# A change to a kernel

A Trainium2 kernel in Tile. Each change is traced through the code before it is run; then its result is given, and at the end why.

## The inputs

From the reference program:

~~~python
kernel_name = 'mk_cond_resid_d1_seqx_r2_c37050'
_drawn_inputs = setup_inputs
def setup_inputs(seed: int=0):
    np.random.seed(seed)
    _w = jnp.asarray
    def _rec_inputs():
        import jax
        import jax.numpy as jnp
        _rk = jax.random.key(seed)
        x = 7.22e-05 + 1 * jax.random.normal(jax.random.fold_in(_rk, 1), (8, 512, 1024), jnp.float32)
        _lenS = 512 - jax.random.randint(jax.random.fold_in(_rk, 7), (8,), 0, max(1, 512 // 4) + 1, jnp.int32)
        _lenS2 = 512 - jax.random.randint(jax.random.fold_in(_rk, 8), (8,), 0, max(1, 512 // 4) + 1, jnp.int32)
        cond_2048 = jax.random.bernoulli(jax.random.fold_in(_rk, 11), 0.5063, (8, 1024)).astype(jnp.float32)
        return (x, cond_2048)
    x, cond_2048 = _rec_inputs()
    def _L0_cond_setup():
        import jax, jax.numpy as jnp
        import numpy as np
        NH = 8
        NEG = -1e+30
        key = jax.random.key(seed)
        k1, k2, k3, k4 = jax.random.split(key, 4)
        B, D, T = (4, 512, 1024)
        x = jax.random.normal(k1, (B, D, T), dtype=jnp.float32)
        mask = jax.random.randint(k2, (B, T), 0, 2).astype(jnp.float32)
        lim = float(np.sqrt(6.0 / (D + D)))
        Wq = jax.random.uniform(k3, (D, D), dtype=jnp.float32, minval=-lim, maxval=lim)
        Wo = jax.random.uniform(k4, (D, D), dtype=jnp.float32, minval=-lim, maxval=lim)
        return {'x': x, 'mask': mask, 'Wq': Wq, 'Wo': Wo}
    _L0_cond_all = _L0_cond_setup()
    _L0_cond_in = {k: v for k, v in _L0_cond_all.items() if k in ('Wq', 'Wo')}
    del _L0_cond_all
    return {'x': x, 'cond_2048': cond_2048, 'L0_cond_Wq': _L0_cond_in['Wq'], 'L0_cond_Wo': _L0_cond_in['Wo']}
def setup_inputs(seed=0):
    import zlib
    import numpy as np
    out = dict(_drawn_inputs(seed))
    spreads = {}
    factors = {}
    for name, (base, spread) in spreads.items():
        noise = np.random.default_rng([zlib.crc32(name.encode()), seed]).standard_normal(out[name].shape)
        drawn = base * np.exp(spread * noise) if base else spread * noise
        out[name] = jnp.asarray(drawn.astype(out[name].dtype))
    for name, factor in factors.items():
        out[name] = (out[name] * factor).astype(out[name].dtype)
    return out
~~~

## The kernel

This version passes the check below. Parts that the changes do not touch are left out, as marked.

~~~python
import math
from collections import defaultdict, deque
from contextlib import ExitStack
import concourse.bass as bass
import concourse.tile as tile
from concourse import mybir
from concourse.masks import make_identity
from concourse._compat import with_exitstack
F32 = mybir.dt.float32
I32 = mybir.dt.int32
BF16 = mybir.dt.bfloat16
AF = mybir.ActivationFunctionType
ALU = mybir.AluOpType
AX = mybir.AxisListType
PSUM = bass.MemoryType.PSUM
# ... lines 16 to 19 left out
Q = 32
SHORT = 544
LONG = 576
TINY = 1e-26
@with_exitstack
def attention_of_all_tokens(ctx, tc, x, mask, out, ident, wqT, woT):
    nc = tc.nc
    B, D, T = x.shape
    P = 128
    DK = D // NH
    SCALE = 1.0 / math.sqrt(DK)
    ND = D // P
    NT = T // P
# ... lines 33 to 35 left out
    A = P // Q
    sb = ctx.enter_context(tc.tile_pool(name="gsb", bufs=2))
    ps = ctx.enter_context(tc.tile_pool(name="gps", bufs=2, space=PSUM))
    dr = ctx.enter_context(tc.tile_pool(name="gdr", bufs=2, space=DRAM))
    def bank(name):
        return ps.tile([P, NB], F32, tag="t", name=name, bufs=4)
    xs, cqs, ncs, npens = {}, {}, {}, {}
    def load_batch(b):
        xs[b] = []
        for c in range(ND):
            xt = sb.tile([P, T], F32, tag="x", name=f"x_{b}_{c}", bufs=ND)
# ... lines 47 to 64 left out
    def prep_tasks(b, pr):
        nm = f"{b}_{pr}"
        qT = sb.tile([P, T], F32, tag="qT", name=f"qT_{nm}", bufs=1)
        def project(n):
            cols = slice(n * NB, (n + 1) * NB)
            pq = bank(f"pq_{nm}_{n}")
            for dc in range(ND):
                nc.tensor.matmul(
                    pq,
                    wqT[:, dc, pr * P : (pr + 1) * P],
                    xs[b][dc][:, cols],
                    start=(dc == 0),
                    stop=(dc == ND - 1),
                )
            nc.scalar.copy(qT[:, cols], pq)
            if n < NN - 1:
                return
            for h in range(2):
                rows = slice(h * DK, (h + 1) * DK)
                q2 = sb.tile([P, T], F32, tag="q2", name=f"q2_{nm}_{h}", bufs=3)
                nc.sync.dma_start(q2[0:DK, :], qT[rows, :])
                nc.sync.dma_start(q2[DK:P, 0:NB], qT[rows, NB:T])
                nc.sync.dma_start(q2[DK:P, NB:T], qT[rows, 0:NB])
                k2 = sb.tile([P, NB], F32, tag="k2", name=f"k2_{nm}_{h}", bufs=3)
                nc.gpsimd.tensor_tensor(k2, q2[:, 0:NB], ncs[b], ALU.mult)
                q2s[b, pr, h], k2s[b, pr, h] = q2, k2
# ... lines 91 to 100 left out
        if (b, pr) not in vds:
# ... lines 102 to 109 left out
    es, rs, sums, ris, tes, rbs, cTs, avs = {}, {}, {}, {}, {}, {}, {}, {}
    def scores(u):
        b, pr, h, c = u
        nm = "%d_%d_%d_%d" % u
        q2, k2 = q2s[b, pr, h], k2s[b, pr, h]
        s = ps.tile([P, T], F32, tag="s", name=f"s_{nm}")
        for r in range(2):
            at = (c * P + r * NB) % T
            nc.tensor.matmul(
                s[:, r * NB : (r + 1) * NB],
                q2[r * DK : (r + 1) * DK, at : at + P],
                k2[r * DK : (r + 1) * DK, :],
                start=True,
                stop=True,
            )
        if c == 0:
            sums[b, pr, h] = sb.tile([P, NT], F32, tag="sum", name=f"sum_{nm}")
            rs[b, pr, h] = sb.tile([P, T // Q, NT, Q], F32, tag="r", name=f"r_{nm}")
        e = sb.tile([P, T], F32, tag="e", name=f"e_{nm}", bufs=3)
        least = sb.tile([P, 1], F32, tag="least", name=f"least_{nm}", bufs=4)
        nc.vector.tensor_tensor_reduce(
            e, s, npens[b], cqs[b][:, c : c + 1], BIG, ALU.add, ALU.min, least
        )
        nc.scalar.activation(
            e, e, AF.Exp, bias=least, scale=-1.0, accum_out=sums[b, pr, h][:, c : c + 1]
        )
        es[u] = e
    def turn(u):
        b, pr, h, c = u
        nc.vector.transpose(
            rs[b, pr, h][:, :, c, :], es.pop(u).rearrange("p (b j) -> p b j", j=Q)
        )
# ... lines 142 to 144 left out
    def shares(head):
        b, pr, h = head
        nm = "%d_%d_%d" % head
        ri = ris.pop(head)
        pt = bank(f"pr_{nm}")
# ... lines 150 to 152 left out
        row = dr.tile([NT, P], F32, tag="row", name=f"row_{nm}")
# ... lines 154 to 160 left out
    def attend(head, part):
        b, pr, h = head
        nm = "%d_%d_%d" % head
# ... lines 164 to 180 left out
        rows = slice(h * DK, (h + 1) * DK)
# ... lines 182 to 208 left out
    def output(b, ec, n):
        nm = f"{b}_{ec}_{n}"
# ... lines 211 to 213 left out
        po = bank(f"po_{nm}")
# ... lines 215 to 229 left out
    with tc.manual_schedule():
# ... lines 231 to 236 left out
        last = None
        for i in range(len(heads) + 1):
            head = heads[i] if i < len(heads) else None
            before = heads[i - 1] if i else None
            if head:
                b, pr, h = head
                if h == 0:
                    nxt = order.index((b, pr)) + 1
# ... lines 245 to 249 left out
            for s in range(NT // 2):
                for c in (2 * s, 2 * s + 1):
# ... lines 252 to 257 left out
                    last = (*head, c) if head else None
# ... lines 259 to 271 left out
def attention_of_kept_tokens(ctx, tc, x, mask, wq, wo, out, ident, wqT, woT, verdict, flag):
    nc = tc.nc
    B, D, T = x.shape
    P = 128
    DK = D // NH
    SCALE = 1.0 / math.sqrt(DK)
    ND = D // P
    NT = T // P
    NB = 512
    NN = T // NB
    A = P // Q
    NQ = 4
    G16 = D // Q
    TQ = T // A
    KQ = TQ // Q
# ... lines 287 to 289 left out
    NC = -(-LONG // P)
    LAST = NC - 1
    LP = LAST * P
    W = NC * P
    assert LP < SHORT <= LP + Q and LONG == LP + DK and DK == P // 2
    NK = KH = END = 0
    sizes, places = [], []
    heads = [slice(h * DK, (h + 1) * DK) for h in range(2)]
    def fit_to(n):
        nonlocal NK, KH, END
        NK, KH, END = n, n // 2, n - LP
        assert DK % END == 0
        sizes[:] = [P] * LAST + [END]
        places[:] = [slice(END + c * P, END + (c + 1) * P) for c in range(LAST)] + [slice(0, END)]
    sb = ctx.enter_context(tc.tile_pool(name="fsb", bufs=2))
    ps = ctx.enter_context(tc.tile_pool(name="fps", bufs=2, space=PSUM))
    dr = ctx.enter_context(tc.tile_pool(name="fdr", bufs=2, space=DRAM))
    keep = ctx.enter_context(tc.tile_pool(name="keep", bufs=1))
    within = keep.tile([P, Q], F32, name="within")
    key = keep.tile([P, NC], F32, name="key")
    kept = keep.tile([P, B], F32, name="kept")
    origin = keep.tile([P, NT], I32, name="origin")
    block_origin = keep.tile([P, B, KQ], I32, name="block_origin")
    pads = keep.tile([P, B, NC], F32, name="pads")
    pens = keep.tile([P, B, NC], F32, name="pens")
    blanks = keep.tile([P, B, NC], F32, name="blanks")
    low = keep.tile([P, 2, LAST], F32, name="low")
    lowest = keep.tile([P, Q], F32, name="lowest")
    sums = [keep.tile([P, 2, NC], F32, name=f"sums_{i}") for i in range(2)]
    ris = [keep.tile([P, Q], F32, name=f"ris_{i}") for i in range(2)]
    turned = keep.tile([B * A, KQ, B * A], F32, name="turned")
    tick = keep.tile([1, 1], F32, name="tick")
    seen = {}
    ranks = dr.tile([B * A, TQ], F32, name="ranks", bufs=1)
    rows_of_x = [dr.tile([T + 1, D], F32, name=f"xd_{b}", bufs=1) for b in range(B)]
    def bank(name, tag="t"):
        return ps.tile([P, NB], F32, tag=tag, name=name, bufs=2)
    weights = {}
    xs, xbars, xins, xcs, searches = {}, {}, {}, {}, {}
    stores = [[], []]
    homes_of_x = [keep.tile([P, G16, TQ], F32, name=f"x_{i}") for i in range(XB)]
    for b in range(B):
        xs[b] = homes_of_x[b % XB]
    def by_quarter(t, a):
        return t.rearrange("(g f) (a n) -> a f g n", f=Q, a=A)[a]
    def load_half(b, r):
        cols = slice(r * TQ // 2, (r + 1) * TQ // 2)
        for a in range(A):
# ... lines 338 to 347 stand in the diff
        )
# ... lines 349 to 358 stand in the diff
        if i == 0:
            xbars[b] = sb.tile([P, G16], F32, tag="xbar", name=f"xbar_{b}")
        cols = slice(i * ND, (i + 1) * ND)
        nc.vector.tensor_reduce(xbars[b][:, cols], xs[b][:, cols, :], axis=AX.X, op=ALU.add)
    def place_ranks(b):
        if b:
            rank = sb.tile([P, T], F32, tag="rank", name=f"rank_{b}", bufs=1)
        else:
            rank = ps.tile([P, 2, NB], F32, tag="s", name="rank_0").rearrange("p r n -> p (r n)")
        found = sb.tile([P, NC], F32, tag="found", name=f"found_{b}")
        if b:
            source = sb.tile([P, NC], I32, tag="source", name=f"source_{b}")
        else:
            source = keep.tile([P, NC], I32, name="source_0")
        searches[b] = rank, found, source
    def load_ranks(b, queue=None):
        place_ranks(b)
        (queue or nc.sync).dma_start(
# ... lines 377 to 379 left out
    def search(b, i, by_sign=False):
        rank, found, source = searches[b]
        junk = sb.tile([P, T], BF16, tag="junk", name=f"junk_{b}_{i}", bufs=1)
        col = slice(i, i + 1)
        n = T - i * P
        if by_sign:
# ... lines 386 to 393 left out
            nc.vector.tensor_scalar(
                source[:, col], found[:, col], 0.5, i * P + n / 2, ALU.mult, ALU.add
            )
            return
        nc.vector.tensor_scalar(
            junk[:, :n], rank[:, i * P :], key[:, col], 0.0, ALU.is_le, ALU.add, accum_out=found[:, col]
        )
        nc.vector.tensor_scalar(source[:, col], found[:, col], float(i * P), None, ALU.add)
    def hold(at):
        if at:
            pair, c = at
            nc.gpsimd.tensor_copy(tick, sums[pair[1] % 2][0:1, 0, c : c + 1])
    def gather(b, i, at=None):
        hold(at)
        n = sizes[i]
        if i == 0:
            xins[b] = []
        xin = sb.tile([P, D], F32, tag="xin", name=f"xin_{b}_{i}", bufs=NC)
        nc.gpsimd.indirect_dma_start(
            out=xin[:n, :],
            out_offset=None,
            in_=rows_of_x[b],
            in_offset=bass.IndirectOffsetOnAxis(ap=searches[b][2][:n, i : i + 1], axis=0),
        )
        xins[b].append(xin)
    def place_tokens(b):
        if b not in xcs:
            xcs[b] = sb.tile([P, ND, NK + 1], F32, tag="xc", name=f"xc_{b}", bufs=2)
    def collect(b, i, tag="t", copy=None):
# ... lines 423 to 425 left out
        pt = bank(f"xc_{b}_{i}", tag)
        for d in range(ND):
            nc.tensor.transpose(
                pt[:, d * n : (d + 1) * n], xin[:n, d * P : (d + 1) * P], ident[:n, :n]
            )
        (copy or nc.vector.tensor_copy)(
            xcs[b][:, :, i * P : i * P + n],
            pt[:, : ND * n].rearrange("p (d n) -> p d n", d=ND),
        )
    def put_mean(b):
        place_tokens(b)
        pm = bank(f"mean_{b}")
# ... lines 438 to 441 left out
        nc.vector.tensor_scalar(xcs[b][:, :, NK], pm[:, :ND], 1.0 / T, None, ALU.mult)
    qTs, qms, vs, tops, biases, shares = {}, {}, {}, {}, {}, {}
    def project(pair, hf):
        b, pr = pair
        nm = f"{b}_{pr}"
        if hf == 0:
            qTs[pair] = sb.tile([P, W], F32, tag="qT", name=f"qT_{nm}", bufs=2)
        qT = qTs[pair]
        n = KH + hf
        pq = bank(f"pq_{nm}_{hf}")
        for d in range(ND):
            nc.tensor.matmul(
                pq[:, :n],
                wqT[:, d, pr * P : (pr + 1) * P],
                xcs[b][:, d, hf * KH : hf * KH + n],
                start=(d == 0),
                stop=(d == ND - 1),
            )
        note(nc.scalar.copy(qT[:, hf * KH : (hf + 1) * KH], pq[:, :KH]))
        if hf == 1:
            nc.scalar.copy(
                qT[:, NK:W].rearrange("p (r k) -> p r k", k=END),
                pq[:, KH - END : KH].unsqueeze(1).to_broadcast([P, (W - NK) // END, END]),
            )
            qms[pair] = sb.tile([P, 1], F32, tag="qm", name=f"qm_{nm}", bufs=4)
            nc.vector.tensor_copy(qms[pair], pq[:, KH : KH + 1])
    def turn_values(pair, last):
        nm = "%d_%d" % pair
# ... lines 470 to 473 left out
        at, n = (LAST, 1) if last else (0, LAST)
        pt = bank(f"v_{nm}_{at}")
# ... lines 476 to 483 left out
    def square(pair):
        sq = sb.tile([P, NC, P], F32, tag="sq", name="sq_%d_%d" % pair, bufs=1)
        nc.scalar.activation(sq, vs[pair], AF.Square)
        return sq
    def top_of(pair, sq):
        nm = "%d_%d" % pair
        lengths = sb.tile([P, 2 * NC], F32, tag="len", name=f"len_{nm}")
        nc.vector.tensor_reduce(
# ... lines 492 to 494 left out
            op=ALU.add,
# ... lines 496 to 498 left out
    def bias_of(pair):
        b, pr = pair
        nm = f"{b}_{pr}"
        pt = bank(f"top_{nm}")
        nc.tensor.transpose(pt[:, :P], tops.pop(pair).to_broadcast([P, P]), ident)
        m = sb.tile([P, 1], F32, tag="m", name=f"m_{nm}")
        note(nc.vector.tensor_reduce(m, pt[:, :P], axis=AX.X, op=ALU.max))
        nc.vector.tensor_scalar(m, m, -SCALE, None, ALU.mult)
        biases[pair] = sb.tile([P, NC], F32, tag="bias", name=f"bias_{nm}")
        nc.vector.tensor_scalar(biases[pair], pens[:, b, :], m, None, ALU.add)
    def blank_share(pair):
        b, pr = pair
        nm = f"{b}_{pr}"
        share = sb.tile([P, NC], F32, tag="share", name=f"share_{nm}")
        nc.scalar.activation(share, biases[pair], AF.Exp)
        nc.vector.tensor_tensor(share, share, blanks[:, b, :], ALU.mult)
        nc.vector.tensor_tensor(share, pads[:, b, :], share, ALU.subtract)
        shares[pair] = share
    es, rbs, plain, cTs, avs, begun = {}, {}, {}, {}, {}, set()
    reader = [None, None]
# ... lines 519 to 529 stand in the diff
                    for r in range(2):
                        to = slice(r * DK, (r + 1) * DK)
                        at = c * P + r * DK
                        nc.tensor.matmul(
                            s[h][to, hf, :KH],
                            qT[heads[h], at : at + DK],
                            qT[heads[h], hf * KH : (hf + 1) * KH],
# ... lines 537 to 545 stand in the diff
                    to = slice(hf * DK, (hf + 1) * DK)
                    nc.tensor.matmul(
                        s[to, h, :KH],
                        qT[heads[h], LP : LP + DK],
                        qT[heads[h], hf * KH : (hf + 1) * KH],
# ... lines 551 to 557 stand in the diff
                of[h],
                AF.Exp,
                bias=biases[pair][:, c : c + 1],
                scale=SCALE,
                accum_out=acc[:, h, c : c + 1],
            )
        es[pair, c] = e
    def weigh(pair, c, cross):
        v, e = vs[pair], es[pair, c]
        first = (pair, c) not in begun
        begun.add((pair, c))
        if c == 0 and first:
            avs[pair] = [bank("av_%d_%d_%d" % (*pair, hf), "av") for hf in range(2)]
        for r in range(2):
            rows = slice(r * DK, (r + 1) * DK)
            hf = r ^ cross
            for h in range(2):
                mm = nc.tensor.matmul(
                    avs[pair][hf][heads[h], :KH],
                    v[rows, c, heads[h]],
                    e[rows, h, hf, :] if c < LAST else e[rows, h, :],
                    start=(c == 0 and first),
                    stop=(c == LAST),
                )
                if reader[1]:
                    tc.add_manual_dep(mm.ins, reader[1], behind, reason="other row tiles' banks")
# ... lines 584 to 594 stand in the diff
        weigh(pair, c - 1, cross)
    def place_contexts(pair):
        cTs[pair] = sb.tile([P, NK], F32, tag="cT", name="cT_%d_%d" % pair, bufs=2 * ND - 1)
        return cTs[pair]
    def end_values(pair):
        cT = place_contexts(pair)
        for hf, av in enumerate(avs.pop(pair)):
            nc.scalar.copy(cT[:, hf * KH : (hf + 1) * KH], av[:, :KH])
    def end_values_last(pair):
        cT = place_contexts(pair)
        for hf, av in enumerate(avs.pop(pair)):
            cols = slice(hf * KH, (hf + 1) * KH)
            nc.vector.tensor_tensor(cT[:, cols], av[:, :KH], plain[pair][:, cols], ALU.mult)
        nc.vector.tensor_copy(cT[:, NK - 1 : NK], qms.pop(pair))
    def spread(pair, inv):
        rb = sb.tile([P, W], F32, tag="rb", name="rb_%d_%d" % pair)
        rbs[pair] = rb.rearrange("p (c a j) -> p a c j", a=A, j=Q)
        plain[pair] = rb
        for at, n in ((0, LAST), (LAST, 1)):
            pt = bank("rb_%d_%d" % (pair[1], at))
            for i in range(n):
                for h in range(2):
                    nc.tensor.matmul(
                        pt[h * DK : (h + 1) * DK, i * P : (i + 1) * P],
                        inv[:, h, at + i : at + i + 1].to_broadcast([P, DK]),
                        ident,
# ... lines 621 to 623 left out
            nc.scalar.copy(rb[:, at * P : (at + n) * P], pt[:, : n * P])
    def inverses(pair):
        b, pr = pair
        acc, ri = sums[pr % 2], ris[pr % 2]
        nc.vector.tensor_tensor(
            acc, acc, shares.pop(pair).unsqueeze(1).to_broadcast([P, 2, NC]), ALU.add
# ... lines 630 to 637 left out
        b, pr = pair
# ... lines 639 to 642 left out
        row = dr.tile([P, Q], F32, tag="row", name=f"row_{b}_{pr}")
# ... lines 644 to 649 left out
    def sum_last(pair):
        rb = rbs[pair]
        end = rb[:, 0, LAST, :]
        nc.vector.tensor_tensor(end, end, rb[:, A // 2, LAST, :], ALU.add)
# ... lines 654 to 656 left out
    def contexts(pair):
        sum_last(pair)
        cT, rb = cTs[pair], rbs.pop(pair)
        full = cT[:, :LP].rearrange("p (c a j) -> p a c j", a=A, j=Q)
        nc.vector.tensor_tensor(full, full, rb[:, :, :LAST, :], ALU.mult)
        nc.vector.tensor_tensor(cT[:, LP:], cT[:, LP:], rb[:, 0, LAST, :END], ALU.mult)
        nc.vector.tensor_copy(cT[:, NK - 1 : NK], qms.pop(pair))
    ods, gs, wholes, pos = {}, {}, {}, {}
    def place_outputs(b):
        if b not in ods:
            ods[b] = dr.tile([NK, D], F32, tag="od", name=f"od_{b}")
        return ods[b]
    def output(b, i, k, of=2):
        n = sizes[i]
        parts = P // n
        w = D // parts
        if k == 0:
            pos[b, i] = bank(f"po_{b}_{i}")
        po = pos[b, i]
        for pr in range(k * ND // of, (k + 1) * ND // of):
            for j in range(parts):
                nc.tensor.matmul(
                    po[j * n : (j + 1) * n, :w],
                    cTs[b, pr][:, i * P : i * P + n],
                    woT[:, pr, j * w : (j + 1) * w],
                    start=(pr == 0),
                    stop=(pr == ND - 1),
                )
        if k + 1 < of:
            return
# ... lines 687 to 723 stand in the diff
                block_origin[a * Q : (a + 1) * Q, :, :],
                turned.rearrange("t k (b a) -> t b k a", a=A)[:, :, :, a],
            )
        by_chunk = turned[:, :, (B - 1) * A : B * A].rearrange("t (h k) a -> t k a h", h=2)
        for k in range(A):
            nc.vector.tensor_copy(
                origin[k * Q : (k + 1) * Q, :].rearrange("t (a h) -> t a h", h=2),
                by_chunk[:, k, :, :],
            )
    def fetch(b, i, at):
        hold(at)
        g = sb.tile([P, D], F32, tag="g", name=f"g_{b}_{i}", bufs=GB)
        nc.gpsimd.indirect_dma_start(
            out=g,
            out_offset=None,
            in_=ods[b],
# ... lines 740 to 742 left out
    def finish_block(b, i):
        whole = sb.tile([P, G16, Q], F32, tag="whole", name=f"whole_{b}_{i}", bufs=2)
        nc.vector.transpose(whole, gs.pop((b, i)).rearrange("p (g f) -> p g f", f=Q))
        part = xs[b][:, :, i * Q : (i + 1) * Q]
        nc.gpsimd.tensor_tensor(part, whole, part, ALU.add)
        n = KQ // 2
        if (i + 1) % n == 0:
            cols = slice((i + 1 - n) * Q, (i + 1) * Q)
            def store():
                for a in range(A):
                    nc.sync.dma_start(
                        by_quarter(out[b], a)[:, :, cols], xs[b][a * Q : (a + 1) * Q, :, cols]
                    )
            stores[0].append(store)
    def load_last():
        xs[B] = homes_of_x[B % XB].rearrange("p (d r) n -> p d (r n)", d=ND)
        for d in range(ND):
            nc.sync.dma_start(xs[B][:, d, :], x[B - 1, d * P : (d + 1) * P, :])
    def fetch_last(b):
        for i in range(NT):
            tag, bufs = ("xin", NC) if i < NT - GB else ("g", GB)
            g = sb.tile([P, D], F32, tag=tag, name=f"g_{b}_{i}", bufs=bufs)
            rows = min(NK, END + (i + 1) * P)
# ... lines 766 to 772 stand in the diff
    def finish_tokens(b, i):
        xr = xs[B][:, :, i * P : (i + 1) * P]
        pt = bank(f"o_{b}_{i}", ("t", "av")[i % 2])
        for d in range(ND):
            cols = slice(d * P, (d + 1) * P)
            nc.tensor.transpose(pt[:, cols], gs[b, i][:, cols], ident)
        nc.vector.tensor_tensor(xr, pt.rearrange("p (d t) -> p d t", d=ND), xr, ALU.add)
# ... lines 780 to 782 left out
    def issue_stores():
        for store in stores[1]:
            store()
        stores[1] = stores[0]
        stores[0] = []
    pairs = [(b, pr) for b in range(B) for pr in range(ND)]
    def load_weights(w, nm, queue=None):
        ws = []
        for e in range(ND):
            t = sb.tile([P, D], F32, tag="g", name=f"{nm}_{e}", bufs=GB)
            (queue or nc.sync).dma_start(t, w[e * P : (e + 1) * P, :])
            ws.append(t)
        return ws
    def load_wo():
        weights["wo"] = load_weights(wo, "wo")
    def turn_weights(wT, nm, d, tag="t"):
        pt = bank(f"{nm}_t{d}", tag)
        for e in range(ND):
            nc.tensor.transpose(
                pt[:, e * P : (e + 1) * P], weights[nm][e][:, d * P : (d + 1) * P], ident
            )
        nc.scalar.copy(wT[:, d, :], pt)
    def early():
# ... lines 806 to 813 stand in the diff
        upto = sb.tile([P, 3, TQ], F32, tag="e", name="upto", bufs=4)
        order = upto[:, 2, :]
        at = keep.tile([P, 2], F32, name="at")
        fold = keep.tile([P, 1], F32, name="fold")
        before = keep.tile([BA, B, A], F32, name="before")
        same = keep.tile([BA, B], F32, name="same")
# ... lines 820 to 831 left out
        count(order, [[1, TQ]], 0)
# ... lines 833 to 837 left out
        nc.gpsimd.tensor_copy(before, same.unsqueeze(2).to_broadcast([BA, B, A]))
        where(before, before, [[A, B], [1, A]], ALU.is_gt, 0, -1)
        count(key, [[P, NC]], 1)
        for ri in ris:
            nc.gpsimd.memset(ri, 1.0)
        nc.vector.tensor_scalar(at, at, fold, None, ALU.add)
# ... lines 844 to 846 left out
        spread = sb.tile([BA, 3, TQ], F32, tag="e", name="spread", bufs=4)
# ... lines 848 to 853 left out
        pt = bank("mcol_t")
# ... lines 855 to 859 left out
        nc.scalar.copy(mcol, pt[:, : 2 * BA])
        pr = bank("rank_t")
        for h in range(2):
            nc.tensor.matmul(
                pr[:BA, :TQ], mcol[:, h * BA : (h + 1) * BA], upto[:, h, :], start=(h == 0), stop=False
            )
        nc.tensor.matmul(
            pr[:BA, :TQ], before.rearrange("p b a -> p (b a)"), spread[:, 0, :], start=False, stop=True
        )
        pk = bank("kept_t", "av")
        nc.tensor.matmul(pk[:, 0:B], spread[:, 0, :P], same, start=True, stop=True)
        nc.tensor.matmul(pk[:, B : B + 1], spread[:, 1, :P], ones[:, 0:1], start=True, stop=True)
        rank = keep.tile([BA, TQ], F32, name="rank_row")
        nc.scalar.copy(rank, pr[:BA, :TQ])
# ... lines 874 to 876 left out
        for a in range(A):
            nc.tensor.matmul(
                searches[0][0][:, a * TQ : (a + 1) * TQ],
                ident[:BA, a : a + 1].to_broadcast([BA, P]),
# ... lines 881 to 886 left out
        nc.vector.tensor_scalar(most[:, 1:2], pk[:, B : B + 1], float(T), None, ALU.mult)
        nc.vector.tensor_scalar(key[DK:P, LAST:NC], key[DK:P, LAST:NC], float(-DK), None, ALU.add)
        seen["between"] = keep.tile([P, NC], F32, name="between")
        nc.vector.tensor_scalar(seen["between"], key, 0.5, None, ALU.add)
        nc.vector.tensor_reduce(most[:, 0:1], kept, axis=AX.X, op=ALU.max)
        nc.vector.tensor_tensor(most[:, 0:1], most[:, 0:1], most[:, 1:2], ALU.add)
        nc.vector.tensor_scalar(verdict, most[:, 0:1], float(2 * T), None, ALU.min)
# ... lines 894 to 910 stand in the diff
        seen["zero"] = sb.tile([1, D], F32, tag="oc", name="zero", bufs=OB)
        nc.gpsimd.memset(seen["zero"], 0.0)
        for b in range(B):
            end_rows(b)
        for b in range(B):
            nc.vector.tensor_scalar(pads[:, b, :], key, kept[:, b : b + 1], None, ALU.is_ge)
        nc.vector.tensor_scalar(pens, pads, NEG, None, ALU.mult)
        for i in range(ND):
            add_features(0, i)
    def count_blanks():
        for c in range(LAST):
            nc.vector.tensor_scalar(blanks[:, :, c], kept, -1.0, float(NK), ALU.mult, ALU.add)
        nc.vector.tensor_scalar(
            blanks[:DK, :, LAST], kept[:DK, :], -1.0, float(KH), ALU.mult, ALU.add
        )
        nc.vector.tensor_scalar(blanks[:DK, :, LAST], blanks[:DK, :, LAST], 0.0, None, ALU.max)
        nc.vector.tensor_scalar(
            blanks[DK:P, :, LAST], kept[DK:P, :], -1.0, float(NK), ALU.mult, ALU.add
        )
        nc.vector.tensor_scalar(
            blanks[DK:P, :, LAST], blanks[DK:P, :, LAST], float(KH), None, ALU.min
        )
    def place_all():
        mrow, rank = seen["mrow"], seen["rank"]
        homes = sb.tile([B * A, 2, TQ], F32, tag="oc", name="homes", bufs=OB)
        home, wrap = homes[:, 0, :], homes[:, 1, :]
        seen["home"] = home
        nc.vector.tensor_scalar(home, rank, float(-NK), None, ALU.add)
# ... lines 939 to 944 left out
        nc.vector.tensor_scalar(home, home, float(NK - 1 + END), None, ALU.add)
        nc.vector.tensor_scalar(wrap, home, float(NK), float(-NK), ALU.is_ge, ALU.mult)
        nc.vector.tensor_tensor(home, home, wrap, ALU.add)
    def turn_places():
        nc.vector.transpose(turned, seen["home"].rearrange("p (t k) -> p k t", k=KQ))
    def plan():
        todo = defaultdict(list)
        held = {}
        def put(b, pr, c, task, *args, rank=0):
            todo[b, pr, c].append((rank, task, args))
        def squares(pair):
            turn_values(pair, True)
            held[pair] = square(pair)
        def bias_and_share(pair):
            bias_of(pair)
# ... lines 960 to 966 stand in the diff
            put(b, pr, 4, lambda pair: top_of(pair, held.pop(pair)), ahead, rank=0)
            put(b, pr, 4, bias_and_share, ahead, rank=6.5)
        for n in range(1, B):
            b = n - 2
            if n == 1:
                finds = [(0, 0, 0), (0, 0, 1), (0, 0, 1), (0, 1, 2), (0, 1, 4)]
                turns = [(0, 0, 2), (0, 0, 4), (0, 1, 0), (0, 1, 1)]
                feats = [(0, 1, 2), (0, 1, 4), (0, 2, 0), (0, 2, 1)]
                takes = [(0, 1, 3), (0, 1, 3), (0, 1, 4), (0, 2, 0), (0, 2, 1)]
                mean = (0, 2, 4)
                turned = [(0, 2, 2), (0, 2, 2), (0, 2, 4), (0, 2, 4), (0, 2, 4)]
            else:
                put(b, 1, 3, load_ranks, n)
                put(b, 2, 0, load_half, n, 0)
                put(b, 3, 0, load_half, n, 1)
                finds = [(b, 3, 1), (b, 3, 2), (b, 3, 4), (b + 1, 0, 1), (b + 1, 0, 4)]
# ... lines 983 to 992 stand in the diff
                put(*feats[i], add_features, n, i, rank=8)
            for i in range(NC):
                put(*finds[i], search, n, i, rank=8)
                put(*takes[i], gather, n, i, (takes[i][:2], takes[i][2]), rank=2)
                put(*turned[i], collect, n, i, rank=6)
            put(*mean, put_mean, n, rank=5.5)
        for b in range(B - 1):
            nxt = b + 1
            if b < B - 2:
                for i in range(LAST):
                    first = (nxt, i, 4) if i == 0 else (nxt, i, 3)
                    then = (nxt, 1, 0) if i == 0 else (nxt, i, 4)
                    put(*first, output, b, i, 0, rank=6)
                    put(*then, output, b, i, 1, rank=4.5 if i == 0 else 6)
                put(nxt, 3, 2, output, b, LAST, 0, 1, rank=6)
                slots = [(0, 0), (0, 1), (0, 2), (0, 3), (0, 4), (1, 0), (1, 1), (1, 2)]
                ends = [(0, 4), (1, 0), (1, 1), (1, 2), (1, 4), (2, 0), (2, 1), (2, 2)]
                slots = [(nxt + 1, *at) for at in slots]
                ends = [(nxt + 1, *at) for at in ends]
            else:
                put(nxt, 0, 4, output, b, 0, 0, 1, rank=6)
                put(nxt, 1, 2, output, b, LAST, 0, 1, rank=6)
# ... lines 1015 to 1030 stand in the diff
        put(0, 3, 0, place_all, rank=8)
        put(0, 3, 0, turn_places, rank=8.1)
        put(0, 3, 1, place_blocks, rank=8)
        return todo
    def late(n):
        fit_to(n)
        ods.clear()
        begun.clear()
        reader[:] = None, None
        for i in range(NC):
# ... lines 1041 to 1043 left out
        nc.gpsimd.tensor_copy(xs[1][:, 0, 0:1], xins[0][LAST - 1][:, 0:1])
        for r in range(2):
            load_half(1, r)
        put_mean(0)
        for i in range(NC):
            collect(0, i, ("t", "av")[i % 2], nc.scalar.copy)
        for hf in range(2):
# ... lines 1051 to 1056 stand in the diff
        todo = plan()
        inv = None
        for p, pair in enumerate(pairs):
            b, pr = pair
            before = pairs[p - 1] if p else None
            final = p + 1 == len(pairs)
            for c in range(NC):
                scores(pair, c)
                weigh_behind(pair, before, c)
                if c == 0 and before:
                    end_values(before)
                    if final:
                        inv = inverses(before)
                    else:
                        invert(before)
# ... lines 1072 to 1075 left out
                if final and c == 1:
                    spread(before, inv)
                    contexts(before)
                if before and not final and c == 3 and pr and b:
                    contexts(before)
                for rank, task, args in tasks:
                    if 5 <= rank < 8:
                        task(*args)
                if before and not final and c == 3 and not (pr and b):
                    contexts(before)
                for rank, task, args in tasks:
                    if rank >= 8:
                        task(*args)
# ... lines 1089 to 1102 stand in the diff
        )
        nc.vector.tensor_reduce(worst[:, 1:2], lowest, axis=AX.X, op=ALU.min)
        nc.vector.tensor_tensor(worst[:, 0:1], worst[:, 0:1], worst[:, 1:2], ALU.min)
        pt = bank("worst_t")
        nc.tensor.transpose(pt[:1, :P], worst[:, 0:1], ident)
        one = sb.tile([1, 1], F32, tag="one", name="one")
# ... lines 1109 to 1115 stand in the diff
    return early, late
@with_exitstack
def turn_all_weights(ctx, tc, weights, ident):
    nc = tc.nc
    P, ND, D = weights[0][1].shape
    sb = ctx.enter_context(tc.tile_pool(name="wsb", bufs=2 * ND))
    ps = ctx.enter_context(tc.tile_pool(name="wps", bufs=2, space=PSUM))
    for k, (w, wT) in enumerate(weights):
        rows = []
        for e in range(ND):
            t = sb.tile([P, D], F32, tag="w", name=f"w_{k}_{e}")
            nc.sync.dma_start(t, w[e * P : (e + 1) * P, :])
            rows.append(t)
        for d in range(ND):
            pt = ps.tile([P, D], F32, tag="wt", name=f"wt_{k}_{d}")
            for e in range(ND):
                nc.tensor.transpose(
                    pt[:, e * P : (e + 1) * P], rows[e][:, d * P : (d + 1) * P], ident
                )
            nc.scalar.copy(wT[:, d, :], pt)
@with_exitstack
def kernel_body(
# ... lines 1138 to 1141 left out
    wq: bass.AP,
    wo: bass.AP,
    out: bass.AP,
):
    nc = tc.nc
    B, D, T = x.shape
    P = 128
    ND = D // P
    const = ctx.enter_context(tc.tile_pool(name="const", bufs=1))
    ident = const.tile([P, P], F32, name="ident")
    wqT = const.tile([P, ND, D], F32, name="wqT")
    woT = const.tile([P, ND, D], F32, name="woT")
# ... lines 1154 to 1171 left out
def kernel(**inputs):
# ... lines 1173 to 1179 left out
    for name in _INS:
        a = _np.ascontiguousarray(inputs[name])
        arrays[f"in_{name}_dram"] = a
        args.append(nc.dram_tensor(f"in_{name}_dram", a.shape, _mybir.dt.from_np(a.dtype), kind="ExternalInput").ap())
    for i, (shape, dtype) in enumerate(_OUTS):
        dt = _mybir.dt.from_np(_np.dtype(dtype))
        args.append(nc.dram_tensor(f"out_{i}_dram", shape, dt, kind="ExternalOutput").ap())
# ... lines 1187 to 1191 left out
~~~

## The check

Each version is built for the chip and then run in the instruction-level simulator with its race detector on. The run must end, and the outputs must be finite and agree with the reference within bounds. A version can fail by a data race, a semaphore race, a deadlock, NaN or inf, wrong values, a read of memory that it has not written, or a refusal by the build. The simulator fills memory that was never written with NaN and refuses most reads of bytes that still belong to an earlier tile. Tile gives a tile its slot at its first write; tiles of one tag take their slots in the order in which the code first writes them, while other ready work may be reordered; a deadlock over slots is found when the kernel is built.

## Change 1, to the kernel above

~~~diff
--- before.py
+++ after.py
@@ -338,10 +338,31 @@
             nc.sync.dma_start(
                 xs[b][a * Q : (a + 1) * Q, :, cols], by_quarter(x[b], a)[:, :, cols]
             )
-    def turn(b, i, now=False):
+    def load_first(g):
+        queue = nc.scalar if g % 3 == 2 else nc.sync
+        queue.dma_start(
+            xs[0][:, g, :], x[0, g * Q : (g + 1) * Q, :].rearrange("f (a n) -> a f n", a=A)
+        )
+    def turn_first():
         n = TQ // NQ
-        tag, bufs = ("e", 4) if b == 0 and i > 1 else ("xt", 2)
-        xt = sb.tile([P, n // Q, D], F32, tag=tag, name=f"xt_{b}_{i}", bufs=bufs)
+        tags = (("xt", 2), ("xt", 2), ("e", 4), ("e", 4))
+        xts = [
+            sb.tile([P, n // Q, D], F32, tag=tag, name=f"xt_0_{i}", bufs=bufs)
+            for i, (tag, bufs) in enumerate(tags)
+        ]
+        to = rows_of_x[0][:T, :].rearrange("(p k) c -> p k c", p=P)
+        for h in range(2):
+            gs_of = slice(h * G16 // 2, (h + 1) * G16 // 2)
+            for i, xt in enumerate(xts):
+                nc.vector.transpose(
+                    xt.rearrange("p k (g f) -> p k g f", f=Q)[:, :, gs_of, :],
+                    xs[0][:, gs_of, i * n : (i + 1) * n].rearrange("p g (k t) -> p k g t", t=Q),
+                )
+                if h:
+                    nc.sync.dma_start(to[:, i * n // Q : (i + 1) * n // Q, :], xt)
+    def turn(b, i):
+        n = TQ // NQ
+        xt = sb.tile([P, n // Q, D], F32, tag="xt", name=f"xt_{b}_{i}", bufs=2)
         nc.vector.transpose(
             xt.rearrange("p k (g f) -> p k g f", f=Q),
             xs[b][:, :, i * n : (i + 1) * n].rearrange("p g (k t) -> p k g t", t=Q),
@@ -349,10 +370,7 @@
         def store():
             to = rows_of_x[b][:T, :].rearrange("(p k) c -> p k c", p=P)
             nc.sync.dma_start(to[:, i * n // Q : (i + 1) * n // Q, :], xt)
-        if now:
-            store()
-        else:
-            stores[1].append(store)
+        stores[1].append(store)
     def end_rows(b):
         nc.gpsimd.dma_start(rows_of_x[b][T : T + 1, :], seen["zero"])
     def add_features(b, i):
@@ -519,11 +537,10 @@
     behind = mybir.DependencyInfo(mybir.DependencyClass.Sync, mybir.DependencyReason.DATA)
     def note(read):
         reader[0] = reader[0] or read.ins.name
-    def scores(pair, c):
+    raw = {}
+    def products(pair, c):
         qT, nm = qTs[pair], "%d_%d_%d" % (*pair, c)
-        acc = sums[pair[1] % 2]
         if c < LAST:
-            e = sb.tile([P, 2, 2, KH], F32, tag="e", name=f"e_{nm}", bufs=4)
             s = [ps.tile([P, 2, NB], F32, tag="s", name=f"s_{nm}_{h}") for h in range(2)]
             for hf in range(2):
                 for h in range(2):
@@ -537,9 +554,8 @@
                             start=True,
                             stop=True,
                         )
-            of = [t[:, :, :KH] for t in s]
+            raw[pair, c] = [t[:, :, :KH] for t in s]
         else:
-            e = sb.tile([P, 2, KH], F32, tag="el", name=f"el_{nm}")
             s = ps.tile([P, 2, NB], F32, tag="s", name=f"s_{nm}")
             for h in range(2):
                 for hf in range(2):
@@ -551,7 +567,17 @@
                         start=True,
                         stop=True,
                     )
-            of = [s[:, h, :KH] for h in range(2)]
+            raw[pair, c] = [s[:, h, :KH] for h in range(2)]
+    def scores(pair, c):
+        if (pair, c) not in raw:
+            products(pair, c)
+        of = raw.pop((pair, c))
+        nm = "%d_%d_%d" % (*pair, c)
+        acc = sums[pair[1] % 2]
+        if c < LAST:
+            e = sb.tile([P, 2, 2, KH], F32, tag="e", name=f"e_{nm}", bufs=4)
+        else:
+            e = sb.tile([P, 2, KH], F32, tag="el", name=f"el_{nm}")
         for h in range(2):
             nc.scalar.activation(
                 e[:, h],
@@ -584,11 +610,12 @@
                     reader[1] = None
     def weigh_behind(pair, before, c):
         cross = c in (2, 4)
+        if c == 0 and not before:
+            return
         reader[1], reader[0] = reader[0], None
         if c == 0:
-            if before:
-                weigh(before, LAST - 1, cross)
-                weigh(before, LAST, cross)
+            weigh(before, LAST - 1, cross)
+            weigh(before, LAST, cross)
             return
         if c > 1:
             weigh(pair, c - 2, cross)
@@ -687,37 +714,42 @@
         od = place_outputs(b)
         oc = sb.tile([P, D], F32, tag="oc", name=f"oc_{b}_{i}", bufs=OB)
         nc.scalar.copy(oc[:, :w], po[:, :w])
-        for j in range(parts):
-            nc.gpsimd.dma_start(od[places[i], j * w : (j + 1) * w], oc[j * n : (j + 1) * n, :w])
+        nc.gpsimd.dma_start(od[places[i], :].rearrange("n (j w) -> j n w", j=parts), oc[:, :w])
     partials = {}
     def begin_output(b, i):
         n = sizes[i]
+        parts = P // n
+        w = D // parts
         po = bank(f"pa_{b}_{i}")
         for pr in range(ND - 1):
-            nc.tensor.matmul(
-                po[:n, :],
-                cTs[b, pr][:, i * P : i * P + n],
-                woT[:, pr, :],
-                start=(pr == 0),
-                stop=(pr == ND - 2),
-            )
+            for j in range(parts):
+                nc.tensor.matmul(
+                    po[j * n : (j + 1) * n, :w],
+                    cTs[b, pr][:, i * P : i * P + n],
+                    woT[:, pr, j * w : (j + 1) * w],
+                    start=(pr == 0),
+                    stop=(pr == ND - 2),
+                )
         pa = sb.tile([P, D], F32, tag="xin", name=f"pa_{b}_{i}", bufs=NC)
-        note(nc.scalar.copy(pa[:n, :], po[:n, :]))
+        note(nc.scalar.copy(pa[:, :w], po[:, :w]))
         partials[i] = pa
     def end_output(b, i, tag):
         n = sizes[i]
+        parts = P // n
+        w = D // parts
         od = place_outputs(b)
         po = bank(f"po_{b}_{i}", tag)
-        nc.tensor.matmul(
-            po[:n, :],
-            cTs[b, ND - 1][:, i * P : i * P + n],
-            woT[:, ND - 1, :],
-            start=True,
-            stop=True,
-        )
+        for j in range(parts):
+            nc.tensor.matmul(
+                po[j * n : (j + 1) * n, :w],
+                cTs[b, ND - 1][:, i * P : i * P + n],
+                woT[:, ND - 1, j * w : (j + 1) * w],
+                start=True,
+                stop=True,
+            )
         oc = sb.tile([P, D], F32, tag="oc", name=f"oc_{b}_{i}", bufs=OB)
-        nc.vector.tensor_tensor(oc[:n, :], po[:n, :], partials[i][:n, :], ALU.add)
-        nc.sync.dma_start(od[places[i], :], oc[:n, :])
+        nc.vector.tensor_tensor(oc[:, :w], po[:, :w], partials[i][:, :w], ALU.add)
+        nc.sync.dma_start(od[places[i], :].rearrange("n (j w) -> j n w", j=parts), oc[:, :w])
     def place_blocks():
         for a in range(A):
             nc.vector.tensor_copy(
@@ -766,7 +798,7 @@
             nc.gpsimd.indirect_dma_start(
                 out=g,
                 out_offset=None,
-                in_=ods[b],
+                in_=ods[b][:rows, :],
                 in_offset=bass.IndirectOffsetOnAxis(ap=origin[:, i : i + 1], axis=0),
             )
             gs[b, i] = g
@@ -806,8 +838,8 @@
         BA = B * A
         mrow = keep.tile([BA, TQ], F32, name="mrow")
         nc.sync.dma_start(mrow, mask.rearrange("b (a n) -> (b a) n", a=A))
-        for r in range(2):
-            load_half(0, r)
+        for g in range(G16):
+            load_first(g)
         make_identity(nc, ident)
         ones = keep.tile([BA, P], F32, name="ones")
         nc.gpsimd.memset(ones, 1.0)
@@ -894,17 +926,12 @@
         nc.vector.tensor_reduce(
             within, ident.rearrange("p (a f) -> p f a", a=A), axis=AX.X, op=ALU.add
         )
-        for i in range(NQ):
-            turn(0, i, True)
-            if i == 1:
-                weights["wq"] = load_weights(wq, "wq")
+        turn_first()
+        weights["wq"] = load_weights(wq, "wq")
         for i in range(NC):
             search(0, i, True)
         for d in range(ND):
             turn_weights(wqT, "wq", d, ("t", "av")[d % 2])
-        warm = bank("warm")
-        for i in range(6):
-            nc.tensor.matmul(warm, ident, wqT[:, i % ND, :], start=True, stop=True)
         nc.vector.memset(low, 1.0)
         nc.vector.memset(lowest, 1.0)
         nc.vector.memset(flag, 1)
@@ -960,7 +987,8 @@
             blank_share(pair)
         for p, (b, pr) in enumerate(pairs[:-1]):
             ahead = pairs[p + 1]
-            put(b, pr, 0, project, ahead, 0, rank=5)
+            if p:
+                put(b, pr, 0, project, ahead, 0, rank=5)
             put(b, pr, 1, project, ahead, 1, rank=5)
             put(b, pr, 2, turn_values, ahead, False, rank=5)
             put(b, pr, 3, squares, ahead, rank=5)
@@ -983,10 +1011,10 @@
                 turns = [(b, 2, 4), (b, 3, 0), (b + 1, 0, 0), (b + 1, 0, 1)]
                 feats = [(0, 2), (1, 0), (1, 1), (2, 1)]
                 feats = [(b + 1, *at) for at in feats]
-                takes = [(0, 3), (0, 4), (1, 0), (1, 1), (1, 2)]
+                takes = [(0, 3), (0, 4), (1, 3), (1, 4), (1, 4)]
                 takes = [(b + 1, *at) for at in takes]
                 mean = (b + 1, 2, 2)
-                turned = [(1, 2), (1, 2), (2, 2), (2, 2), (2, 0)]
+                turned = [(1, 2), (1, 2), (2, 2), (2, 2), (2, 1)]
                 turned = [(b + 1, *at) for at in turned]
             for i in range(NQ):
                 put(*turns[i], turn, n, i, rank=8)
@@ -1015,16 +1043,16 @@
                 put(nxt, 1, 3, output, b, 1, 0, 1, rank=6)
                 put(nxt, 1, 4, output, b, 2, 0, 1, rank=6)
                 put(nxt, 2, 3, output, b, 3, 0, 1, rank=6)
-                slots = [(nxt, 2, 4)] + [(nxt, 3, (i + 1) // 2) for i in range(NT - 1)]
-                ends = [(nxt, 3, c) for c in (1, 2, 3, 4, 4)]
+                slots = [(nxt, 2, 4)] * 2 + [(nxt, 3, i // 2) for i in range(NT - 2)]
+                ends = [(nxt, 3, 1 + i // 2) for i in range(NT)]
             for i in range(NT):
                 put(*slots[i], fetch, b, i, (slots[i][:2], slots[i][2]), rank=3)
             for i, at in enumerate(ends):
                 put(*at, finish_block, b, i, rank=8)
         last = B - 1
         put(last, 1, 3, load_last)
-        for i in range(NC):
-            put(last, 3, (1, 2, 3, 4, 4)[i], begin_output, last, i, rank=7)
+        for i in range(LAST - 1):
+            put(last, 3, 1 + i, begin_output, last, i, rank=7)
         for d in range(ND):
             put(0, 3, 3 + d // 2, turn_weights, woT, "wo", d, rank=7)
         put(0, 2, 1, load_wo)
@@ -1051,6 +1079,8 @@
             project(pairs[0], hf)
         turn_values(pairs[0], False)
         turn_values(pairs[0], True)
+        products(pairs[0], 0)
+        project(pairs[1], 0)
         top_of(pairs[0], square(pairs[0]))
         bias_of(pairs[0])
         blank_share(pairs[0])
@@ -1089,14 +1119,14 @@
                 issue_stores()
         last = pairs[-1]
         weigh_behind(None, last, 0)
+        begin_output(B - 1, LAST - 1)
         spread(last, inverses(last))
+        begin_output(B - 1, LAST)
+        issue_stores()
         sum_last(last)
         end_values_last(last)
-        for j, i in enumerate((0, LAST, *range(1, LAST))):
+        for j, i in enumerate((LAST, *range(LAST))):
             end_output(B - 1, i, ("t", "av")[j % 2])
-        for i in range(5, NT):
-            finish_block(B - 2, i)
-        issue_stores()
         worst = sb.tile([P, 2], F32, tag="worst", name="worst")
         nc.vector.tensor_reduce(
             worst[:, 0:1], low.rearrange("p h c -> p (h c)"), axis=AX.X, op=ALU.min
@@ -1109,7 +1139,6 @@
         nc.vector.tensor_reduce(one, pt[:1, :P], axis=AX.X, op=ALU.min)
         nc.vector.tensor_scalar(one, one, TINY, None, ALU.is_lt)
         nc.vector.tensor_copy(flag, one)
-        issue_stores()
         fetch_last(B - 1)
         for i in range(NT):
             finish_tokens(B - 1, i)
~~~

### Trace

1. Inventory, in diff order.
- `load_first`, `turn_first`: 16 loads of `xs[0]`, split over sync and scalar; four `xt` tiles (tags `xt`, `e`). `turn` loses `now`.
- `products` is split from `scores`; `raw` carries the `s` PSUM views.
- `weigh_behind` returns early for the first pair at c = 0, before `reader` is shifted.
- `output`, `begin_output`, `end_output`: the last chunk is packed into column tiles; one store with "n (j w) -> j n w".
- `fetch_last` reads `ods[b][:rows, :]`.
- `early`: loads and weights reordered, `warm` gone.
- `plan`: no project at (0,0,0); later gathers; last-batch fetches, finishes and `begin_output` moved.
- `late`: early `products` and `project`; the tail is reordered.

2. `load_first`. Partition a*32+f of column g receives feature g*32+f, tokens a*256 onward, the layout of `by_quarter`. The SBUF side keeps 128 partitions in dim 0. Shapes are [128,256] and [4,32,256]: equal counts in the same order. No printed line shows whether the builder insists on equal shapes, so nothing is claimed from that.

3. `turn_first`. n = 64, and each `xt` is [128,2,512], 4 KiB as before. Half h=0 writes g 0..7, h=1 writes g 8..15; the store follows only `if h`, so every byte is written. Tag `e` is first written by `upto`, `spread`, then two `xt`: four tiles in four slots.

4. `products`. Is a slot of tag `s` held too long? Pair 0, c = 0 writes two `s` tiles, and nothing printed between there and `scores(pairs[0], 0)` takes another. `raw.pop` leaves no stale key. `project(pairs[1], 0)` reads `xcs[0]`, filled by `collect` and `put_mean` just before; the plan's `if p:` prevents a second one.

5. Packed outputs. With NK = 544, END = 32, parts = 4, w = 128; with 576, 64, 2, 256. Each j starts its own 32-partition quadrants, so one `start` does not clear another's bits. `pa[:, :w]` is fully written before the add. Source partition j*n+row goes to row `row`, columns j*w onward, as in the old loop.

6. `fetch_last`. Row 0..END-1 is the last chunk, END + c*128 chunk c. Chunk i's tokens have rank below (i+1)*128, so a home below END+(i+1)*128 = rows; the mean's home NK-1+END wraps to END-1. The new end order, LAST first, fits. `place_all` is partly left out.

7. Last-batch slots. Fetches: 0,1 at (7,2,4); 2,3 at c=0; 4,5 at c=1; 6,7 at c=2. Finishes: two per c from c=1. The peak is six live `g` tiles (c=1: 0..5; c=2: 2..7). The old plan also peaked at six (c=3: 2..7), so GB is enough. Stores: block 7 at c=4 goes to `stores[0]`, the loop's `issue_stores` moves it, and the tail's single call issues it. None is lost.

8. Gathers for n >= 2: chunks 2, 3, 4 at (1,3), (1,4), (1,4); collects at (2,2), (2,2), (2,1). Each `xins` entry exists before its collect.

9. The `reader` scheme. `weigh` sends row tile r to bank `hf = r ^ cross`, with cross true at c = 2 and 4. When cross flips, each `av` bank passes from one row tile to the other. The only printed guard is `add_manual_dep(mm.ins, reader[1], behind, reason="other row tiles' banks")`: the matmul waits for a noted read of a later PE result. The Trainium skill's PSUM page states that different row tiles may not access one bank at the same time, that software must order them, and that two such writes of one tiling mode into one bank × quadrant collide. Order on the PE queue is therefore no guard here.

10. Does the early return break this? For the first pair at c = 1, `reader[1]` is an old note, but no weigh of that pair came before. At c = 2, `project(ahead, 1)` at c = 1 has noted a copy. That closes the first pair.

11. Every flip needs a `note` between two `weigh_behind` calls. For ordinary pairs at c = 4, `bias_and_share` calls `bias_of`, which notes. Pair (7,3) has no pair ahead, as the loop is over `pairs[:-1]`. Its notes come from `begin_output`.
- Old: i = 0,1,2 at c = 1,2,3 and i = 3,4 at c = 4.
- New: `range(LAST - 1)` with `1 + i`: i = 0,1,2 at c = 1,2,3. Nothing at c = 4.

12. By hand for (7,3):
- c = 2: `reader[1]` is the copy of `begin_output` 0.
- c = 3: that of 1.
- c = 4: that of 2; then `reader[0] = None`. cross is true; weigh(2), weigh(3): r=0 to av[1], then r=1 to av[0].
- Tasks at c = 4: `finish_block` 6 and 7, with a vector transpose and a gpsimd add, no note. The activations in `scores` are not noted, and `scores` runs before `weigh_behind` anyway.
- Tail: `weigh_behind(None, last, 0)` takes `reader[1] = None`; cross is false. `weigh(last, 3, False)` begins with r=0 into av[0].

13. Does the tail's `begin_output(B - 1, LAST - 1)` supply it? It comes after `weigh_behind`, so its note is too late. Does a data wait stand in? The first matmuls use `es[pair, 3]` and `vs`, already used by the c = 4 weigh, so they bring no new wait. `if reader[1]:` skips the manual dependency. Is another matmul issued between? None in the printed c = 4 tasks or tail. So r=1 into av[0][heads[h]] is followed at once by r=0 into the same bank and partitions, a different row tile. Lines 1072 to 1075 are left out, but a note there would have to cover exactly this trip, and no printed line suggests it.

14. Weighing. Layouts, slots and stores hold up. The removed c = 4 `begin_output` notes carried the only wait that orders the final flip, and the gap stands on every run of `late`. The forecast is two unordered TensorE writes from different row tiles into one PSUM bank, reported as a race. The lesser doubts are the unequal DMA shapes and the left-out lines.

Verdict before the run: it fails with a data race (chance of passing: 13 in 100).

### Result

The version failed with a data race.

~~~text
PsumBankConflict: PSUM bank conflict (core 0): PE WRITE(av_7_3_0_7087) and the earlier PE WRITE(av_7_3_0_7087) both use PSUM bank 3, partitions 0-31, and nothing orders them: the earlier instruction is PE instruction #3221 and engine PE is only synchronized with PE instructions through #3210. PSUM collision: two Tensor Engine matmuls from different row tiles (stationary operands at SBUF partitions 64 and 0, tiling mode 64x64) write the same PSUM bank quadrant (partitions 0-63 and 0-63) without ordering. The PE array runs different row tiles of one tiling mode concurrently; on trn2 this is NRT error 1004 (PSUM_COLLISION) at 4 or more fp32 columns per matmul and silently wrong sums at 1-2 columns.
Prior Instruction I-7231 :  PE Matmult out=[dt.float32@av_7_3_0_7087_set:[[512, 64], [1, 272]]] in=[dt.float32@e_7_3_3_7190_set+69632:[[1088, 64], [1, 272]], dt.float32@v_7_3_6939_set+41344:[[640, 64], [1, 64]]] start_tensor_calc=False stop_tensor_calc=False tile_size=(64, 64) tile_position=(64, 0) 
Current Instruction I-7239 :  PE Matmult out=[dt.float32@av_7_3_0_7087_set:[[512, 64], [1, 272]]] in=[dt.float32@e_7_3_3_7190_set:[[1088, 64], [1, 272]], dt.float32@v_7_3_6939_set+384:[[640, 64], [1, 64]]] start_tensor_calc=False stop_tensor_calc=False tile_size=(64, 64) tile_position=(0, 0) 
~~~

## Trying a fix

Steps 11 to 13 found it: `av_7_3_0_7087` in bank 3 takes I-7231 (row 64), then I-7239 (row 0), with PE known only through #3210. A noted read must precede the tail's `weigh_behind`; moving the tail's `begin_output(B - 1, LAST - 1)` ahead supplies one and keeps it out of c = 4.

~~~diff
--- before.py
+++ after.py
@@ -1119,6 +1119,6 @@
                 issue_stores()
         last = pairs[-1]
+        begin_output(B - 1, LAST - 1)
         weigh_behind(None, last, 0)
-        begin_output(B - 1, LAST - 1)
         spread(last, inverses(last))
         begin_output(B - 1, LAST)
~~~

The PE products of `begin_output` follow I-7231 in queue order, and its noted copy waits for them. `weigh_behind` moves that note to `reader[1]`, so the first tail matmul waits behind the old row tile. The contexts it reads are of pairs already finished, and the order of the `t` and `xin` tiles stays the same. A fault hidden later in the tail or in `fetch_last` is the remaining risk; it weighs little. Chance of passing: 85 in 100.

The patched version stopped with an error in the simulator.

~~~text
ValueError: Out of bounds access - some indices were bigger than the bounds check: 159. The first is 161 as a uint32, in I-7342.
~~~

### A second try, on top of the first

The first fault is gone; one that it hid now shows. Bound 159 is `rows - 1` for i = 0 with END = 32, and the index is 161, so step 6 erred. `turn_first` stores token a*256 + k*32 + t as row a*256 + t*8 + k, and `turned` splits by "p (t k) -> p k t"; with `by_chunk` that puts k = 4h..4h+3 in column 2a+h of `origin`. If ranks follow those rows, as is likely from the left-out lines, chunk 0 is scattered over the first 256 rows, not 128. `rows` goes wrong once the change uses it in `ods[b][:rows, :]`. The bound must cover the whole quarter: END + (i // 2 + 1) * TQ, capped at NK. That keeps the sliced read. `fetch` and `gather` take whole tensors.

~~~diff
--- before.py
+++ after.py
@@ -795,5 +795,5 @@
             tag, bufs = ("xin", NC) if i < NT - GB else ("g", GB)
             g = sb.tile([P, D], F32, tag=tag, name=f"g_{b}_{i}", bufs=bufs)
-            rows = min(NK, END + (i + 1) * P)
+            rows = min(NK, END + (i // 2 + 1) * TQ)
             nc.gpsimd.indirect_dma_start(
                 out=g,
~~~

A token of quarter a has at most (a + 1) * 256 kept tokens up to itself, so its home lies below END plus that count; wrapped homes lie below END. The limits become 288 and NK for NK = 544, 320 and NK for 576. They end where whole chunks end, so the stores of chunks LAST, 0 and 1 precede the first gathers. The left-out lines and faults still unseen beyond this gather are the risk. Chance of passing: 87 in 100.

The patched version passed the check.

The runs bear out both causes: the race went with the first patch, and the full pass came with both, so the new bound was not tested alone. The pair cures both faults; no chip ran it. Given up: the last weighs wait for chunk 3's `begin_output` and its copy, gather 0 also waits for chunk 1's store, and gather 2 for chunk 3's. Planning a noting `begin_output` at c = 4 would also mend the flip. The rank order was inferred partly over left-out lines.

## Why change 1 failed

Two rules decide. Different row tiles of one tiling mode may not write one PSUM bank and quadrant unordered, as the message and the Trainium skill's PSUM page say; queue order is not enough. Before the change, the note of `begin_output` 3 at c = 4 guarded the last flip; `reader[0] = reader[0] or read.ins.name` keeps the first note, so that of `begin_output` 4 was dropped. A chip would be harmed: error 1004 at 4 or more columns, and here there are 272.

The second rule: a sliced gather source must hold every index that the gather uses. Before the change `in_=ods[b]` offered all NK rows, so the narrow `rows` did no harm.

The trace in hindsight. Steps 11 to 13 decided the first fault, and the message names exactly their pair.

Step 6 is false: "Chunk i's tokens have rank below (i+1)*128". `source` indexes the permuted rows of `rows_of_x`, so ranks run in row order. Chunk 0 reaches row 251, so its rank, counted from 0, can reach 251; the bound holds for odd i. `rows` was unsafe at i = 0 and 2; from i = 3 on it is NK, all rows. The second run reached this at i = 0 with index 161, which is rank 129 plus END = 32. The patched version widens the bound to whole quarters.

Step 13 leaned partly on left-out lines, 1072 to 1075. The race settles the doubt about a note there.

To carry over. When tasks that also record a reader for `add_manual_dep` are moved, recount, for every flip of row tile against bank including the one in the tail, which `note` falls between the two `weigh_behind` calls. When a gather's source is cut to a slice, derive its bound from the order in which the indices were ranked.
